# A change to a kernel

A Trainium2 kernel in raw Bass. Each change is traced through the code before it is run; then its result is given, and at the end why.

## The inputs

The reference program's inputs, by name, type and shape:

~~~text
L0_attn_x: float32 [16, 256, 128]
L0_attn_w_qkv: float32 [128, 384]
L0_attn_b_qkv: float32 [384]
L0_attn_w_out: float32 [128, 128]
L0_attn_b_out: float32 [128]
L0_attn_w1_rpe: float32 [1, 32]
L0_attn_b1_rpe: float32 [32]
L0_attn_w2_rpe: float32 [32, 16]
L0_attn_b2_rpe: float32 [16]
L0_ffn_router_weight: float32 [8, 128]
L0_ffn_router_bias: float32 [8]
L0_ffn_gate_up_proj: float32 [8, 128, 512]
L0_ffn_gate_up_bias: float32 [8, 512]
L0_ffn_down_proj: float32 [8, 256, 128]
L0_ffn_down_bias: float32 [8, 128]
L1_attn_qk_w: float32 [128, 256]
L1_attn_qk_b: float32 [256]
L1_attn_v_w: float32 [128, 128]
L1_attn_cproj_w: float32 [128, 128]
L1_attn_resid_gain: float32 [1, 16, 1, 1]
L1_attn_skip_gain: float32 [1, 16, 1, 1]
L1_attn_centre_gain: float32 [1, 16, 1, 1]
L1_ffn_W: float32 [128, 128]
L1_ffn_b: float32 [128]
L1_ffn_V_r: float32 [128, 32]
L1_ffn_C: float32 [128, 32]
~~~

## The kernel

This version passes the check below. Parts that the changes do not touch are left out, as marked.

~~~python
from contextlib import ExitStack
import concourse.bass as bass
from concourse import mybir
ALU = mybir.AluOpType
ACT = mybir.ActivationFunctionType
F32 = mybir.dt.float32
BF16 = mybir.dt.bfloat16
U32 = mybir.dt.uint32
I32 = mybir.dt.int32
AX = mybir.AxisListType
P = 128
B, T, D = 16, 256, 128
H, HD = 16, 8
Q4 = 4
NT = B * T // P
E, I = 8, 256
TOPK = 2
G = 8
SLOT_TILES = NT * TOPK + E
BIASES = 5 * E + 1
FLIGHT = 8
SPARE = FLIGHT * P
# ... lines 23 to 28 left out
PARTS = 3
# ... lines 30 to 33 left out
MROW = 96
REL = 512
TAB = 384
C_EYE, C_MA, C_MB = 0, P, 2 * P
# ... lines 38 to 46 left out
PAIR_OF_MINUS_ONES = float.fromhex("-0x1.017f00p+0")
class Step:
    def __init__(self, k, J=0, period=3, count=B):
        self.k, self.J, self.period, self.count = k, J, period, count
    def n(self, d=0):
        return self.k + d + self.period * self.J
    def turn(self, d=0):
        return (self.k + d) // self.period + self.J
    def has(self, d=0):
        return 0 <= self.k + d < self.count
    def buf(self, d=0):
        return (self.k + d) % self.period
class Shared:
    pass
def build(nc, x_in, w_qkv, b_qkv, w_out, b_out, w1_rpe, b1_rpe, w2_rpe, b2_rpe, router_w, router_b,
          gu_w, gu_b, down_w, down_b, qk_w, qk_b, v_w, cproj_w, resid, skip, centre, f_w, f_b, f_v, f_c,
          consts, rel, out):
    with ExitStack() as ctx:
# ... lines 65 to 75 left out
        v.ps = ctx.enter_context(nc.psum_tensor("ps", [P, 8, 512], F32))
        v.x = sb("x", [P, NT, D])
        v.rows = sb("rows", [P, NT, D + 2])
        v.gate = v.rows[:, :, 0:D]
        v.xnT = sb("xnT", [P, NT * P])
        v.probs = sb("probs", [P, 8, 1024])
        v.qs = sb("qs", [P, 3, H, T], BF16)
        v.ks = sb("ks", [P, 3, H, T], BF16)
# ... lines 84 to 104 left out
        v.feff = sb("feff", [P, D])
        v.onesb = sb("onesb", [P, P], BF16)
# ... lines 107 to 119 left out
        v.on = sb("on", [P, T])
# ... lines 121 to 123 left out
        v.stat = sb("stat", [P, 4, NT])
        v.eps = sb("eps", [P, 1])
        v.wgu = v.qs[:, 1:3].rearrange("p b h t -> p (b h t)").bitcast(F32).rearrange("p (e n) -> p e n", e=E)
        v.wdn = v.ks[:, 1].rearrange("p h t -> p (h t)").bitcast(F32).rearrange("p (e c n) -> p e c n", e=E, c=2)
        v.biases = v.tabA[:].rearrange("p h u -> p (h u)")[:, 0:BIASES * P]
        v.w_load, v.b_zero, v.b_load = sem("ex_weights"), sem("ex_bias_zero"), sem("ex_biases")
        v.squares = v.probs[:, 6:8, :].rearrange("p a b -> p (a b)").rearrange("p (t d) -> p t d", d=D)
# ... lines 131 to 134 left out
        v.bias3_d = nc.dram_tensor("bias3_d", (PARTS, BIASES, P), BF16, kind="Internal")
        v.slots_in = nc.dram_tensor("slots_in", (SLOT_TILES * P, D + 2), F32, kind="Internal")
        v.mixed = nc.dram_tensor("mixed", (SPARE + TOPK * B * T, D), F32, kind="Internal")
# ... lines 138 to 145 stand in the diff
    at = [0]
    def take(n, rows=P):
        at[0] += n
# ... lines 149 to 160 left out
    zero = take(D + 2)
# ... lines 162 to 166 left out
    eye = cst[:, C_EYE:C_EYE + P]
# ... lines 168 to 186 left out
    tr, trc, lg = sem("su_tr"), sem("su_trc"), sem("su_lg")
# ... lines 188 to 192 left out
    with nc.Block() as block:
        def small_weights(dve):
            dve.wait_ge(small_mm, 1)
            nc.vector.tensor_scalar(v.cols[:, 0:1], ps[:, 2, 0:1], QSCALE, None, ALU.mult).then_inc(small_cp, 1)
            nc.vector.tensor_copy(v.cols[:, 1:3], ps[:, 2, 1:3]).then_inc(small_cp, 1)
            nc.vector.tensor_scalar(v.cols[:, 3:4], ps[:, 2, 3:4], QSCALE, None, ALU.mult).then_inc(small_cp, 1)
# ... lines 199 to 202 left out
            nc.vector.tensor_copy(bvb, v.cols[:, 2:3].broadcast_to([P, P])).then_inc(small_cp, 1)
            dve.wait_ge(small_mm, 2)
            nc.vector.tensor_copy(v.bo[:], ps[:, 3, 0:P]).then_inc(small_cp, 1)
            nc.vector.tensor_copy(v.feff[:], ps[:, 3, P:2 * P]).then_inc(small_cp, 1)
            nc.vector.memset(ones128, 1.0).then_inc(small_cp, 1)
        def routing(dve, meanwhile):
            L, cand, one1, L2, one2, both, ew = (rt[:, k] for k in range(7))
            m1, m2, rk, gap = (small[:, NT * k:NT * k + NT] for k in range(4))
            cnt, tiles, ends = (small[:, 4 * NT + E * k:4 * NT + E * k + E] for k in range(3))
# ... lines 212 to 225 left out
            dve.wait_ge(lg, G)
# ... lines 227 to 231 left out
            nc.vector.tensor_tensor(both, one1, one2, ALU.add).then_inc(chosen, 1)
# ... lines 233 to 266 left out
        def _(sp):
# ... lines 268 to 313 left out
            sp.dma_start(v.slots_in[:, :].rearrange("(t p) d -> p t d", p=P),
                         zero.unsqueeze(1).broadcast_to([P, SLOT_TILES, D + 2])).then_inc(eb_load, 16)
# ... lines 316 to 319 left out
        def _(pool):
            for buf in range(3):
                nc.gpsimd.memset(v.qs[:, buf].bitcast(F32), 0.0).then_inc(zeroed, 1)
                nc.gpsimd.memset(v.ks[:, buf].bitcast(F32), 0.0).then_inc(zeroed, 1)
            nc.gpsimd.memset(v.vpad[:], 0.0).then_inc(zeroed, 1)
            nc.gpsimd.memset(v.onespad[:], 0.0).then_inc(zeroed, 1)
            pool.wait_ge(zeroed, 8)
            for i in range(4):
                nc.gpsimd.memset(v.onespad[:, i, 8 * i:8 * i + 8], 1.0).then_inc(zeroed, 1)
            pool.wait_ge(zeroed, 12)
            nc.gpsimd.memset(v.ks[MROW:P].rearrange("p b h t -> p (b h t)").bitcast(F32), PAIR_OF_MINUS_ONES).then_inc(zeroed, 1)
        @block.vector
        def _(dve):
            nc.vector.memset(v.eps[:], EPS).then_inc(ln, 1)
            nc.vector.memset(zero, 0.0).then_inc(eb_parts, 1)
            nc.vector.memset(v.ones[:], 1.0).then_inc(copied, 1)
            nc.vector.memset(v.onesb[:], 1.0).then_inc(copied, 1)
# ... lines 337 to 340 left out
            nc.vector.tensor_scalar(hid[0:RPE, :], relb, rpc[:, 0:1], rpc[:, 1:2], ALU.mult, ALU.add).then_inc(hidden, 1)
# ... lines 342 to 346 left out
            nc.vector.tensor_copy(v.eyeb[:], eye).then_inc(copied, 1)
# ... lines 348 to 364 left out
            nc.vector.tensor_copy(rowsp[:, 5, :].rearrange("p (h d) -> p h d", d=HD),
                                  gains[0:1, 0, :].unsqueeze(2).broadcast_to([1, H, HD])).then_inc(copied, 1)
# ... lines 367 to 382 left out
        def _(act):
            act.wait_ge(router_mm, 1)
            nc.scalar.activation(v.rwT[:], ps[:, 3, 0:E], ACT.Copy).then_inc(router_cp, 1)
            def transposed(groups):
                for g in groups:
                    act.wait_ge(tr, g + 1)
                    nc.scalar.activation(xnT[:, 512 * g:512 * g + 512], ps[:, 4 + g % 2, :], ACT.Copy).then_inc(trc, 1)
            layernorm_square(nc, act, v, ln, sq, 0)
            layernorm_root(nc, act, v, ln, rs, 0)
            transposed(range(0, 2))
            layernorm_square(nc, act, v, ln, sq, 1)
            transposed(range(2, 3))
            layernorm_root(nc, act, v, ln, rs, 1)
            transposed(range(3, G))
            for k in range(2 * NB):
                act.wait_ge(tab_mm, k + 1)
                n = k % NB
                nc.scalar.activation(tabs[k // NB][:, 512 * n:512 * n + 512], ps[:, 4 + k % 3, :], ACT.Copy).then_inc(tab_cp, 1)
                if k == 2 * NB - 8:
                    act.wait_ge(chosen, 3)
                    ew, gap = rt[:, 6], small[:, 3 * NT:4 * NT]
                    nc.scalar.activation(ew, ew, ACT.Exp).then_inc(ex, 1)
                    nc.scalar.activation(gap, gap, ACT.Exp).then_inc(ex, 1)
        @block.tensor
        def _(pe):
# ... lines 408 to 420 left out
            for g in range(G + 1):
                if g < G:
# ... lines 423 to 425 left out
                    for c in range(4):
                        mm = nc.tensor.transpose(ps[:, 4 + g % 2, P * c:P * c + P], gate[:, 4 * g + c, :], eye)
                    mm.then_inc(tr, 1)
                if g >= 1:
                    pe.wait_ge(trc, g)
                    for t in range(4 * g - 4, 4 * g):
                        mm = nc.tensor.matmul(ps[:, 7, E * t:E * t + E], xnT[:, P * t:P * t + P], v.rwT[:],
# ... lines 433 to 456 left out
def layernorm_vector(nc, dve, v, ln, sq, rs, x_load, half):
# ... lines 458 to 462 left out
    nc.vector.tensor_reduce(s, xh, AX.X, ALU.add).then_inc(ln, 1)
    dve.wait_ge(ln, n + 1)
    nc.vector.tensor_scalar(m, s, 1.0 / D, None, ALU.mult).then_inc(ln, 1)
    dve.wait_ge(ln, n + 2)
    nc.vector.tensor_tensor(gh, xh, m.unsqueeze(2).broadcast_to([P, 16, D]), ALU.subtract).then_inc(ln, 1)
    dve.wait_ge(sq, half + 1)
    nc.vector.tensor_reduce(var, v.squares, AX.X, ALU.add).then_inc(ln, 1)
    dve.wait_ge(rs, half + 1)
    nc.vector.reciprocal(r, r).then_inc(ln, 1)
    dve.wait_ge(ln, n + 5)
    nc.vector.tensor_tensor(gh, gh, r.unsqueeze(2).broadcast_to([P, 16, D]), ALU.mult).then_inc(ln, 1)
def layernorm_square(nc, act, v, ln, sq, half):
    act.wait_ge(ln, 6 * half + 4)
    nc.scalar.activation(v.squares, v.gate[:, 16 * half:16 * half + 16, :], ACT.Square).then_inc(sq, 1)
def layernorm_root(nc, act, v, ln, rs, half):
    a = slice(16 * half, 16 * half + 16)
    act.wait_ge(ln, 6 * half + 5)
    nc.scalar.activation(v.stat[:, 2, a], v.stat[:, 1, a], ACT.Sqrt, bias=v.eps[:, 0:1], scale=1.0 / D).then_inc(rs, 1)
def pipeline(eng, body, first, loop, rounds, last, period, count):
    for k in range(first, loop):
        body(Step(k, 0, period, count))
    with eng.Fori(0, rounds) as J:
        for r in range(period):
            body(Step(loop + r, J, period, count))
    for k in range(loop + period * rounds, last + 1):
        body(Step(k, 0, period, count))
def experts(nc, v):
    sem = v.sem
    ps, cst, wgu, wdn, biases = v.ps, v.cst, v.wgu, v.wdn, v.biases
    eye = cst[:, C_EYE:C_EYE + P]
    at = [0]
# ... lines 494 to 501 left out
    onesb = v.onesb[:]
# ... lines 503 to 516 left out
    with nc.Block() as block:
        @block.sync
        def _(sp):
            def body(s):
                if s.has(1):
                    b = s.buf(1)
                    if s.has(-7):
                        done = 2 * (s.n(-7) + 1)
                        sp.wait_ge(y_evac, done if isinstance(done, int) else sp.snap(sp.to_reg(done)))
                    sp.dma_start(xg[:, b, :], v.slots_in[bass.ds(s.n(1) * P, P), :]).then_inc(x_load[b], 16)
            run(sp, body)
        @block.tensor
        def _(pe):
# ... lines 530 to 535 left out
            def body(s):
                if s.has():
                    e = expert(s, 0)
                if s.has(1):
                    b = s.buf(1)
                    pe.wait_ge(x_load[b], 16 * (s.turn(1) + 1))
                    if s.has(-1):
                        pe.wait_ge(x_evac, s.n(-1) + 1)
                    nc.tensor.transpose(ps[:, 2 + b % 2, 0:P], xg[:, b, 0:D], eye).then_inc(x_full, 1)
# ... lines 545 to 555 left out
                if s.has(-2):
# ... lines 557 to 560 left out
                    for c in range(2):
                        mm = nc.tensor.transpose(ps[:, 4 + b, P * c:P * c + P], ac[:, b, P * c:P * c + P], eye)
                    mm.then_inc(a_full, 1)
# ... lines 564 to 576 left out
        def _(act):
            def body(s):
                if s.has(1):
                    b = s.buf(1) % 2
                    act.wait_ge(x_full, s.n(1) + 1)
                    if s.has(-1):
                        act.wait_ge(gu_full, s.n(-1) + 1)
                    nc.scalar.activation(xgT[:, b, :], ps[:, 2 + b, 0:P], ACT.Copy).then_inc(x_evac, 1)
                if s.has(-2):
                    b = s.buf(-2) % 2
                    act.wait_ge(a_full, s.n(-2) + 1)
                    if s.has(-4):
                        act.wait_ge(dn_full, s.n(-4) + 1)
                    nc.scalar.activation(acT[:, b, :], ps[:, 4 + b, 0:I], ACT.Copy).then_inc(a_evac, 1)
                if s.has():
                    b = s.buf() % 2
                    act.wait_ge(clipped, 2 * s.n() + 1)
                    if s.has(-2):
                        act.wait_ge(glu, s.n(-2) + 1)
                    nc.scalar.activation(sg[:, b, :], gt[:, b, :], ACT.Sigmoid, scale=ALPHA).then_inc(sig, 1)
            run(act, body)
        @block.vector
        def _(dve):
            def body(s):
# ... lines 601 to 617 left out
                if s.has(-3):
                    dve.wait_ge(dn_full, s.n(-3) + 1)
                    if s.has(-7):
                        dve.wait_ge(y_store[s.buf(-7) % 4], 16 * (2 * s.turn(-7) + s.buf(-7) // 4 + 1))
# ... lines 622 to 628 left out
        def _(pool):
            def body(s):
                if s.has(-4):
                    pool.wait_ge(y_evac, 2 * (s.n(-4) + 1))
                if s.has():
                    b = s.buf() % 2
                    pool.wait_ge(sig, s.n() + 1)
                    if s.has(-2):
                        pool.wait_ge(a_done, s.n(-2) + 1)
                    nc.gpsimd.tensor_tensor(gl[:, b, :], gt[:, b, :], sg[:, b, :], ALU.mult).then_inc(glu, 1)
                if s.has(-4):
                    b = s.buf(-4)
                    nc.gpsimd.indirect_dma_start(v.mixed[:, :], bass.IndirectOffsetOnAxis(ap=rows[:, b:b + 1], axis=0),
                                                 yo[:, b % 4, :], None).then_inc(y_store[b % 4], 16)
            run(pool, body)
            for b in range(4):
                pool.wait_ge(y_store[b], 16 * (SLOT_TILES // 4))
def middle(nc, v):
    sem = v.sem
    ps, gate, x, xnT, cst, stat = v.ps, v.gate, v.x, v.xnT, v.cst, v.stat
    eye = cst[:, C_EYE:C_EYE + P]
    fb = v.biases[:, 5 * E * P:BIASES * P]
    flat = v.probs[:].rearrange("p a b -> p (a b)")
    ys = flat[:, 0:4096].rearrange("p (g k n) -> p g k n", g=4, k=TOPK)
    sgm = flat[:, 4096:5120].rearrange("p (g n) -> p g n", g=2)
    bst = flat[:, 5120:5168].rearrange("p (g t k) -> p g t k", g=2, t=4)
    mv = flat[:, 5168:5200].rearrange("p (g t k) -> p g t k", g=2, t=8)
    got = [sem(f"mi_loaded{i}") for i in range(4)]
    cleared = sem("mi_stacks_cleared")
    mix, s1 = sem("mi_mix"), sem("mi_sigmoid")
    scaled = sem("mi_scaled")
    res, nrm = sem("mi_residual"), sem("mi_normalise")
    sqt, fin = sem("mi_sqrt"), sem("mi_scale_and_shift")
    RES = 10
    tr, trc, fm, s2, gd = sem("mi_tr"), sem("mi_trc"), sem("mi_ffn"), sem("mi_ffn_sigmoid"), sem("mi_gate")
    def tiles(a, g):
# ... lines 665 to 799 stand in the diff
        self.order = [("A", 0), ("A", 1), ("A", 2)]
        for j in range(count - 3):
            self.order += [("B", j), ("A", j + 3)]
        self.order += [("B", j) for j in range(count - 3, count)]
    def exists(self, k, kind):
        return 0 <= (k if kind == "A" else k - 1) < B
    def slot(self, k, pos):
        return (len(self.order) * k + pos) % 3
    def before(self, k, pos):
        n = len(self.order) * k + pos - 3
        while n >= 0:
            kk, p = divmod(n, len(self.order))
            kind, j = self.order[p]
            if self.exists(kk, kind):
# ... lines 814 to 820 stand in the diff
    cst, vpad, onespad, cols, xb, cum = v.cst, v.vpad, v.onespad, v.cols, v.xb, v.cum
    qkf, qkr, qk3, mx, mres, m3, mT = v.qkf, v.qkr, v.qk3, v.mx, v.mres, v.m3, v.mT
    rden, on, yt, eyeb, maskA, maskB = v.rden, v.on, v.yt, v.eyeb, v.maskA, v.maskB
# ... lines 824 to 828 left out
    def sem(name):
        return v.sem(f"l{layer}_{name}")
    full = {"A": sem("a_full"), "B": sem("b_full")}
    used = {"A": sem("a_used"), "B": sem("b_used")}
    exp_done = sem("exp_done") if layer == 0 else used["B"]
# ... lines 834 to 841 left out
    s1_done, r1_done, s2_done, s3_done = sem("s1"), sem("r1"), sem("s2"), sem("s3")
# ... lines 843 to 850 left out
        labelled = sem("labelled")
    else:
        e_full, e_evac, shaped = sem("e_full"), sem("e_evac"), sem("shaped")
# ... lines 854 to 859 stand in the diff
    LOOP = 3
    MISC = ["QK", "V", "E", "Y", "M"] if layer else ["QK", "V", "Y", "M"]
    LAG = {"QK": 1, "V": 0, "E": -2, "Y": -2, "M": 0}
# ... lines 863 to 866 left out
    def misc_free(eng, s, use):
        at = MISC.index(use)
        for back in range(0, -3, -1):
            for m in reversed(MISC[:at] if back == 0 else MISC):
                if s.has(back + LAG[m]):
                    eng.wait_ge(EVAC[m], COUNT[m] * (s.n(back + LAG[m]) + 1))
                    return
    def heads_of(kind, j):
        if layer == 0:
            return range(4 * (j // 2), 4 * (j // 2) + 4), j % 2, T
        if j < 4:
# ... lines 878 to 884 stand in the diff
            def ahead(*counts):
                return [c if isinstance(c, int) else sp.snap(sp.to_reg(c)) for c in counts]
            def stacks(s):
                b = s.buf(1)
                first, second, third, stored, scored = ahead(
                    s.n(1) + 1, s.n(1) + 1, s.n(1) + 1, 16 * PART_DMAS * (s.turn(1) + 1), NU * (s.n(-2) + 1))
                for c, made, wait in ((0, s1_done, first), (1, s2_done, second), (2, s3_done, third)):
                    sp.wait_ge(made, wait)
                    for a in range(2):
                        rows = PART_ROWS[a][c]
                        sp.dma_start(v.parts_d[b, a, rows].rearrange("r p t -> p r t"),
                                     qk3[:, a, c, :].unsqueeze(1).broadcast_to([P, PARTS - c, T])
                                     ).then_inc(part_st[b], 16)
                sp.wait_ge(part_st[b], stored)
                if s.has(-2):
                    sp.wait_ge(full["B"], scored)
                for a, stack in ((0, qs), (1, ks)):
                    sp.dma_start(stack[0:QROWS, b].rearrange("r h t -> r (h t)"),
                                 v.parts_d[b, a].rearrange("r (d h) t -> (r d) (h t)", d=HD)).then_inc(stack_ld[b], 16)
            def maxima(s):
# ... lines 905 to 907 left out
                sp.dma_start(qs[MROW:MROW + PARTS, b].rearrange("c h (u p) -> c (h u) p", p=P), mT[:]
                             ).then_inc(max_ld[b], 16)
            def body(s):
                if s.has(1):
# ... lines 912 to 917 stand in the diff
                sp.dma_start(v.wgu, v.gu_w.rearrange("e h n -> h e n")).then_inc(v.w_load, 16)
                sp.dma_start(v.wdn, v.down_w.rearrange("e (c i) h -> i e c h", c=2)).then_inc(v.w_load, 16)
                sp.wait_ge(v.b_zero, 1)
# ... lines 921 to 923 left out
            for b in range(3):
                uses = len(range(b, B, 3))
# ... lines 926 to 928 left out
        def rest_one(eng, ops, s):
            eng.wait_ge(s1_done, s.n(1) + 1)
            ops.tensor_tensor(qkr[:], qkf[:], qk3[:, :, 0, :], ALU.subtract).then_inc(r1_done, 1)
        def rest_two(eng, ops, s):
            eng.wait_ge(s2_done, s.n(1) + 1)
            ops.tensor_tensor(qk3[:, :, 2, :], qkr[:], qk3[:, :, 1, :], ALU.subtract).then_inc(s3_done, 1)
        def add_tiles(pool, s, g):
# ... lines 936 to 938 left out
            nc.gpsimd.tensor_tensor(later, later, second, ALU.add).then_inc(added, 1)
        def parts_gpsimd(pool, s):
# ... lines 941 to 945 left out
            nc.gpsimd.tensor_tensor(m3[:, 0], m, nothing, ALU.add).then_inc(max_parts, 1)
# ... lines 947 to 949 left out
            nc.gpsimd.tensor_tensor(m3[:, 1], mres[:], nothing, ALU.add).then_inc(max_parts, 1)
            pool.wait_ge(max_parts, n + 3)
            nc.gpsimd.tensor_tensor(m3[:, 2], mres[:], m3[:, 1], ALU.subtract).then_inc(max_parts, 1)
        @block.gpsimd
        def _(pool):
            if layer == 0:
                for k in range(TOPK):
                    if k:
                        pool.wait_ge(sorted_in, 16 * NT)
                    nc.gpsimd.tensor_copy(v.rows[:, :, D:D + 1], v.rowid[:, k].unsqueeze(2)).then_inc(labelled, 1)
                    nc.gpsimd.tensor_copy(v.rows[:, :, D + 1:D + 2], v.wt[:, k].unsqueeze(2)).then_inc(labelled, 1)
                    pool.wait_ge(labelled, 2 * (k + 1))
                    for t in range(NT):
                        nc.gpsimd.indirect_dma_start(v.slots_in[:, :],
                                                     bass.IndirectOffsetOnAxis(ap=v.place[:, k, t:t + 1], axis=0),
                                                     v.rows[:, t, :], None).then_inc(sorted_in, 16)
                pool.wait_ge(sorted_in, 16 * TOPK * NT)
            def body(s):
                if layer and s.has(-2):
                    for g in range(GROUPS):
                        add_tiles(pool, s, g)
                if s.has(1) and (layer or s.k >= LOOP):
                    rest_one(pool, nc.gpsimd, s)
# ... lines 973 to 978 stand in the diff
            def maximum(s, j, slot):
                heads, t, w = heads_of("A", j)
                dve.wait_ge(full["A"], NU * s.n() + j + 1)
# ... lines 982 to 984 left out
            def add_bias(s, j, slot):
                heads, c, _ = heads_of("B", j)
                off = P * (1 - c)
                dve.wait_ge(full["B"], NU * s.n(-1) + j + 1)
                if s.has(-2):
                    dve.wait_ge(pv_done, NU * s.n(-2) + j + 1)
                nc.vector.tensor_tensor(probs[:, j, :].rearrange("p (h n) -> p h n", n=T),
                                        ring[:, slot].rearrange("p (h n) -> p h n", n=T),
                                        v.tabB[:, heads[0]:heads[0] + 4, off:off + T], ALU.add).then_inc(used["B"], 1)
            def divide(s):
# ... lines 995 to 998 left out
                nc.vector.reciprocal(rden[:], od[:, T:2 * T]).then_inc(rd_done, 1)
# ... lines 1000 to 1002 left out
                if layer == 0:
                    nc.vector.tensor_tensor(on[:], od[:, 0:T], rden[:], ALU.mult).then_inc(on_done, 1)
                else:
                    nc.vector.scalar_tensor_tensor(on[:], od[:, 0:T], cols[:, 5:6], rden[:], ALU.mult, ALU.mult
                                                   ).then_inc(on_done, 1)
            def add_shape(s):
# ... lines 1009 to 1011 left out
                nc.vector.tensor_tensor_scan(cum[:], v.onesT[:], misc[:, T:2 * T], 0.0, ALU.mult, ALU.add).then_inc(e_evac, 1)
                nc.vector.tensor_tensor(on[:], misc[:, 0:T], on[:], ALU.add).then_inc(e_evac, 1)
                dve.wait_ge(e_evac, n + 2)
                nc.vector.tensor_tensor(cum[:], cum[:], v.share, ALU.mult).then_inc(shaped, 1)
                dve.wait_ge(shaped, n + 1)
                nc.vector.tensor_tensor(on[:], on[:], cum[:], ALU.add).then_inc(shaped, 1)
# ... lines 1018 to 1030 left out
            def project(s):
# ... lines 1032 to 1035 left out
                if layer == 0:
                    if s.k == 2:
                        dve.wait_ge(sorted_in, 16 * TOPK * NT)
                    nc.vector.tensor_tensor(g, o, v.bo[:].unsqueeze(1).broadcast_to([P, 2, D]), ALU.add).then_inc(y_evac, 1)
                else:
                    xt = x[:, bass.ds(s.n(-2) * 2, 2), :]
                    if s.has(-3):
                        dve.wait_ge(out_st[s.buf(-3)], 16 * (s.turn(-3) + 1))
                    nc.vector.tensor_tensor(y, o, g, ALU.mult).then_inc(y_evac, 1)
                    dve.wait_ge(y_evac, s.n(-2) + 1)
                    nc.vector.tensor_tensor(y, xt, y, ALU.add).then_inc(fin_done, 1)
            def body(s):
                if layer == 0 and s.k == 0:
                    rest_one(dve, nc.vector, s)
                    rest_two(dve, nc.vector, s)
                for pos, (kind, j) in enumerate(U.order):
                    if layer == 0 and pos == 1 and s.has(-2):
                        divide(s)
                    if U.exists(s.k, kind):
                        (maximum if kind == "A" else add_bias if layer == 0 else lambda *a: None)(s, j, U.slot(s.k, pos))
                    if kind == "A" and j == NU - 1 and s.has() and (layer or s.k < LOOP):
                        maximum_parts(s)
                    if layer and pos == 4 and s.has(-2):
                        divide(s)
                    if layer and pos == 7 and s.has(-2):
                        add_shape(s)
                    if layer == 0 and s.has(1):
                        if pos == 1 and s.k < LOOP and s.k != 0:
                            rest_one(dve, nc.vector, s)
                        if pos == 4 and s.k < LOOP and s.k != 0:
                            rest_two(dve, nc.vector, s)
                    if pos == PROJECT and s.has(-2):
                        project(s)
# ... lines 1069 to 1074 stand in the diff
            def parts_one(s):
                act.wait_ge(qk_full, s.n(1) + 1)
                if s.has():
                    act.wait_ge(s3_done, s.n() + 1)
                nc.scalar.activation(qkf[:, 0], misc[:, 0:T], ACT.Identity, bias=cols[:, bq:bq + 1], scale=QSCALE
                                     ).then_inc(qk_evac, 1)
                nc.scalar.activation(qkf[:, 1], misc[:, T:2 * T], ACT.Identity, bias=cols[:, bk:bk + 1]
                                     ).then_inc(qk_evac, 1)
                act.wait_ge(qk_evac, 2 * (s.n(1) + 1))
                if s.has():
                    act.wait_ge(part_st[s.buf()], 16 * PART_DMAS * (s.turn() + 1))
                nc.scalar.activation(qk3[:, :, 0, :], qkf[:], ACT.Copy).then_inc(s1_done, 1)
            def parts_two(s):
                act.wait_ge(r1_done, s.n(1) + 1)
                nc.scalar.activation(qk3[:, :, 1, :], qkr[:], ACT.Copy).then_inc(s2_done, 1)
            def values(s):
# ... lines 1091 to 1096 left out
                for c in range(2):
                    nc.scalar.activation(dst[:, 4 * c:4 * c + 4, :, 0:HD],
                                               pv[:, c, :].rearrange("p (q i d) -> p q i d", q=4, i=4), ACT.Copy
                                         ).then_inc(v_evac, 1)
            def max_rows(s):
                act.wait_ge(mt_full, s.n() + 1)
                if s.has(-1):
                    act.wait_ge(max_ld[s.buf(-1)], 16 * (s.turn(-1) + 1))
                nc.scalar.activation(mT[:], misc[0:PARTS * 2 * H, 0:P // 2].bitcast(BF16), ACT.Copy).then_inc(mt_evac, 1)
            def exponential(s, j, slot):
                if layer == 0:
                    act.wait_ge(used["B"], NU * s.n(-1) + j + 1)
                    nc.scalar.activation(probs[:, j, :], probs[:, j, :], ACT.Exp).then_inc(exp_done, 1)
                else:
                    act.wait_ge(full["B"], NU * s.n(-1) + j + 1)
# ... lines 1112 to 1119 left out
            def body(s):
                if s.has():
                    if s.has(-1):
                        act.wait_ge(v_full, s.n(-1) + 1)
                    nc.scalar.activation(xb[:], xnT[:, bass.ds(s.n() * T, T)], ACT.Copy).then_inc(xb_done, 1)
                if s.k == 0:
                    parts_one(s)
                    parts_two(s)
                for pos, (kind, j) in enumerate(U.order):
                    if kind == "B" and U.exists(s.k, kind):
                        exponential(s, j, U.slot(s.k, pos))
                    if pos == 1 and s.has(1) and s.k != 0:
                        parts_one(s)
                    if pos == 4 and s.has(1) and s.k != 0:
                        parts_two(s)
                    if pos == 4 and s.has():
                        values(s)
                if layer and s.has(-2):
# ... lines 1138 to 1143 stand in the diff
            def batch_tokens(s, d):
                return xnT[:, bass.ds(s.n(d) * T, T)]
            def slot_free(s, pos):
                former = U.before(s.k, pos)
                if former:
                    kind, j, back = former
                    pe.wait_ge(used[kind], NU * s.n(back - (kind == "B")) + j + 1)
            def first_pass(s, pos, j):
                b, o = s.buf(), ring[:, U.slot(s.k, pos)]
                heads, t, w = heads_of("A", j)
                if j == 0:
                    pe.wait_ge(stack_ld[b], 16 * STACK_DMAS * (s.turn() + 1))
                slot_free(s, pos)
                for n, h in enumerate(heads):
                    last = n == len(heads) - 1
                    q = qs[0:MROW, b, h, P * t:P * t + P]
                    at = o[:, w * n:w * n + w]
                    if layer == 0:
                        if n % 2 == 0:
                            off = P * (1 - t)
                            nc.tensor.matmul(o[:, T * n:T * n + 2 * T], eyeb[:], v.tabA[:, h:h + 2, off:off + T],
                                             start=True, stop=False, skip_group_check=True)
                        mm = nc.tensor.matmul(at, q, ks[0:MROW, b, h, :], start=False, stop=True, skip_group_check=True)
                    elif w == T:
                        if n % 2 == 0:
                            diagonal = o[:, T * n:T * n + 2 * T].rearrange("p (h t) -> p h t", t=T)[:, :, P:T]
                            nc.tensor.matmul(diagonal, eyeb[:], maskA[:].unsqueeze(1).broadcast_to([P, 2, P]),
                                             start=True, stop=False, skip_group_check=True)
                        mm = nc.tensor.matmul(at, q, ks[0:MROW, b, h, :], start=False, stop=True, skip_group_check=True)
                    else:
# ... lines 1174 to 1176 left out
                        mm = nc.tensor.matmul(at, q, ks[0:MROW, b, h, 0:P], start=False, stop=True, skip_group_check=True)
                    if last:
                        mm.then_inc(full["A"], 1)
            def second_pass(s, pos, j):
                b, o = s.buf(-1), ring[:, U.slot(s.k, pos)]
                heads, c, w = heads_of("B", j)
                if j == 0:
                    pe.wait_ge(max_ld[b], 16 * (s.turn(-1) + 1))
                slot_free(s, pos)
                for n, h in enumerate(heads):
                    k = ks[0:MROW + PARTS, b, h, P * c:P * c + P]
                    at = o[:, w * n:w * n + w]
                    if layer == 0:
                        mm = nc.tensor.matmul(at, k, qs[0:MROW + PARTS, b, h, :], start=(n % 2 == 0), stop=True, skip_group_check=True)
                    elif w == T:
# ... lines 1192 to 1195 left out
                        mm = nc.tensor.matmul(at, k, qs[0:MROW + PARTS, b, h, :], start=False, stop=True, skip_group_check=True)
                    else:
# ... lines 1198 to 1200 left out
                        mm = nc.tensor.matmul(at, k, qs[0:MROW + PARTS, b, h, P:T], start=False, stop=True, skip_group_check=True)
                    if n == len(heads) - 1:
                        mm.then_inc(full["B"], 1)
            def values(s, d, j):
# ... lines 1205 to 1212 left out
                for what in range(2 if layer == 0 else 1):
                    for n, h in enumerate(heads):
                        i, q = h // 4, h % 4
                        lhs = vpad[:, b, 4 * c + q, 32 * i:32 * i + 32] if what == 0 else onespad[:, i, :]
                        mm = nc.tensor.matmul(od[32 * q:32 * q + 32, T * what + t0:T * what + T], lhs,
                                              probs[:, j, w * n:w * n + w], start=(j == 0 and what == 0 and i == 0),
                                              stop=(j == NU - 1), skip_group_check=True)
                mm.then_inc(pv_done, 1)
            def sums(s, g):
                pe.wait_ge(added, GROUPS * s.n(-2) + g + 1)
                for q in range(4):
                    mm = nc.tensor.matmul(od[32 * q:32 * q + 32, T:2 * T], onespad[:, g, :], probs[:, g, T * q:T * q + T],
                                          start=False, stop=(g == GROUPS - 1), skip_group_check=True)
                mm.then_inc(sum_done, 1)
            def projections(s):
                misc_free(pe, s, "QK")
                for a in range(2):
                    mm = nc.tensor.matmul(misc[:, T * a:T * a + T], wqk[:, a, :], batch_tokens(s, 1), start=True, stop=True)
                mm.then_inc(qk_full, 1)
            def body(s):
# ... lines 1233 to 1240 left out
                for pos, (kind, j) in enumerate(U.order):
# ... lines 1242 to 1245 left out
                    if pos == 4 and s.has():
# ... lines 1247 to 1249 left out
                        for c in range(2):
                            mm = nc.tensor.matmul(misc[:, P * c:P * c + P], xb[:, P * c:P * c + P], w,
                                                  start=True, stop=True)
                        mm.then_inc(v_full, 1)
# ... lines 1254 to 1258 left out
                    if pos == PROJECT and s.has(-2):
# ... lines 1260 to 1264 left out
                        for c in range(2):
                            mm = nc.tensor.matmul(misc[:, D * c:D * c + D], on[:, P * c:P * c + P], wo[:],
                                                  start=True, stop=True)
                        mm.then_inc(y_full, 1)
                    if U.exists(s.k, kind):
                        (first_pass if kind == "A" else second_pass)(s, pos, j)
                    if kind == "B" and j >= 3 and j % 2 and j - 2 < LATE and s.has(-1):
# ... lines 1272 to 1275 left out
                            sums(s, g)
                if s.has():
                    misc_free(pe, s, "M")
# ... lines 1279 to 1284 stand in the diff
        'L0_ffn_gate_up_proj', 'L0_ffn_gate_up_bias', 'L0_ffn_down_proj', 'L0_ffn_down_bias', 'L1_attn_qk_w',
        'L1_attn_qk_b', 'L1_attn_v_w', 'L1_attn_cproj_w', 'L1_attn_resid_gain', 'L1_attn_skip_gain',
        'L1_attn_centre_gain', 'L1_ffn_W', 'L1_ffn_b', 'L1_ffn_V_r', 'L1_ffn_C']
def _constants():
# ... lines 1289 to 1302 left out
    c[:, C_ROWS:C_SPARE] = SPARE + P * np.arange(NT)[None, :] + p
# ... lines 1304 to 1327 left out
~~~

## The check

Each version is built for the chip and then run in the instruction-level simulator with its race detector on. The run must end, and the outputs must be finite and agree with the reference within bounds. A version can fail by a data race, a semaphore race, a deadlock, NaN or inf, wrong values, a read of memory that it has not written, or a refusal by the build. The simulator fills memory that was never written with NaN and refuses most reads of bytes that still belong to an earlier tile.

## Change 1, to the kernel above

~~~diff
--- before.py
+++ after.py
@@ -138,8 +138,7 @@
         setup(nc, v)
         attention(nc, v, 0)
         experts(nc, v)
-        middle(nc, v)
-        attention(nc, v, 1)
+        attention(nc, v, 1, middle(nc, v))
 def setup(nc, v):
     sem = v.sem
     ps, cst, x, gate, xnT = v.ps, v.cst, v.x, v.gate, v.xnT
@@ -665,135 +664,138 @@
         return a[:, 4 * g:4 * g + 4, :]
     def four(a):
         return a.rearrange("p (t d) -> p t d", d=D)
-    with nc.Block() as block:
-        @block.sync
-        def _(sp):
-            for g in range(G):
-                if g >= 4:
-                    sp.wait_ge(res, RES * (g - 4) + 2)
-                for k in range(TOPK):
-                    first = SPARE + B * T * k + 4 * P * g
-                    sp.dma_start(four(ys[:, g % 4, k]),
-                                 v.mixed[first:first + 4 * P, :].rearrange("(c p) d -> p c d", p=P)).then_inc(got[g % 4], 16)
-        @block.gpsimd
-        def _(pool):
-            for g in range(G + 1):
-                if g in (5, 6):
-                    nc.gpsimd.memset(v.qs[:, g - 4].bitcast(F32), 0.0).then_inc(cleared, 1)
-                if g == 7:
-                    nc.gpsimd.memset(v.ks[:, 1].bitcast(F32), 0.0).then_inc(cleared, 1)
-                if g < G:
-                    y, z = ys[:, g % 4, 0], ys[:, g % 4, 1]
-                    pool.wait_ge(got[g % 4], 32 * (g // 4 + 1))
-                    nc.gpsimd.tensor_tensor(y, y, z, ALU.add).then_inc(mix, 1)
-                if g >= 1:
-                    y, z = ys[:, (g - 1) % 4, 0], ys[:, (g - 1) % 4, 1]
-                    pool.wait_ge(s1, g)
-                    nc.gpsimd.tensor_tensor(z, y, sgm[:, (g - 1) % 2], ALU.mult).then_inc(scaled, 1)
-            pool.wait_ge(cleared, 3)
-            pool.wait_ge(scaled, G)
-            nc.gpsimd.memset(v.ks[MROW:P, 1].bitcast(F32), PAIR_OF_MINUS_ONES).then_inc(cleared, 1)
-        @block.vector
-        def _(dve):
-            def residual(g):
-                n = RES * g
-                z = four(ys[:, g % 4, 1])
-                dve.wait_ge(scaled, g + 1)
-                nc.vector.tensor_tensor(z, z, tiles(gate, g), ALU.mult).then_inc(res, 1)
-                dve.wait_ge(res, n + 1)
-                nc.vector.tensor_tensor(tiles(x, g), tiles(x, g), z, ALU.add).then_inc(res, 1)
-            def moments(g):
-                n = RES * g + 2
-                dve.wait_ge(res, n)
-                for c in range(4):
-                    nc.vector.bn_stats(bst[:, g % 2, c, :], x[:, 4 * g + c, :]).then_inc(res, 1)
-                dve.wait_ge(res, n + 4)
-                if g >= 4:
-                    dve.wait_ge(sqt, g // 2 - 1)
-                for c in range(4):
-                    nc.vector.bn_aggr(mv[:, g // 2 % 2, 4 * (g % 2) + c, :], bst[:, g % 2, c, :]).then_inc(res, 1)
-            def scale_and_shift(k):
-                r, m = stat[:, 2, 8 * k:8 * k + 8], stat[:, 3, 8 * k:8 * k + 8]
-                dve.wait_ge(sqt, k + 1)
-                nc.vector.reciprocal(r, r).then_inc(fin, 1)
-                dve.wait_ge(fin, 2 * k + 1)
-                nc.vector.scalar_tensor_tensor(m, mv[:, k % 2, :, 0], -1.0, r, ALU.mult, ALU.mult).then_inc(fin, 1)
-            def silu(g):
-                dve.wait_ge(s2, g + 1)
-                nc.vector.tensor_tensor(tiles(gate, g), four(ps[:, 4 + g % 4, :]), tiles(gate, g), ALU.mult).then_inc(gd, 1)
-            for k in range(G // 2 + 1):
-                if k < G // 2:
-                    for g in (2 * k, 2 * k + 1):
-                        residual(g)
-                        moments(g)
-                if k >= 1:
-                    silu(2 * k - 2)
-                    silu(2 * k - 1)
-                if k < G // 2:
-                    scale_and_shift(k)
-        @block.scalar
-        def _(act):
-            def mixture_sigmoid(g):
-                act.wait_ge(mix, g + 1)
-                if g >= 2:
-                    act.wait_ge(scaled, g - 1)
-                nc.scalar.activation(sgm[:, g % 2], ys[:, g % 4, 0], ACT.Sigmoid).then_inc(s1, 1)
-            def root(k):
-                act.wait_ge(res, RES * (2 * k + 2))
-                nc.scalar.activation(stat[:, 2, 8 * k:8 * k + 8], mv[:, k % 2, :, 1], ACT.Sqrt, bias=v.eps[:, 0:1]
-                                     ).then_inc(sqt, 1)
-            def normalise(g):
-                act.wait_ge(fin, 2 * (g // 2 + 1))
-                for c in range(4):
-                    t = 4 * g + c
-                    nc.scalar.activation(gate[:, t, :], x[:, t, :], ACT.Identity, bias=stat[:, 3, t:t + 1],
-                                         scale=stat[:, 2, t:t + 1]).then_inc(nrm, 1)
-            def transposed(g):
-                act.wait_ge(tr, g + 1)
-                nc.scalar.activation(xnT[:, 512 * g:512 * g + 512], ps[:, g % 4, :], ACT.Copy).then_inc(trc, 1)
-            def ffn_sigmoid(g):
-                act.wait_ge(fm, g + 1)
-                nc.scalar.activation(tiles(gate, g), four(ps[:, 4 + g % 4, :]), ACT.Sigmoid).then_inc(s2, 1)
-            for k in range(-1, G // 2 + 1):
-                pair = (2 * k, 2 * k + 1)
-                if k + 1 < G // 2:
-                    for g in pair:
-                        mixture_sigmoid(g + 2)
-                if k >= 1:
-                    for g in pair:
-                        ffn_sigmoid(g - 2)
-                if 0 <= k < G // 2:
-                    root(k)
-                    for g in pair:
-                        normalise(g)
-                    for g in pair:
-                        transposed(g)
-        @block.tensor
-        def _(pe):
-            def turn(g):
-                pe.wait_ge(nrm, 4 * (g + 1))
-                if g >= 4:
-                    pe.wait_ge(trc, g - 3)
-                for c in range(4):
-                    mm = nc.tensor.transpose(ps[:, g % 4, P * c:P * c + P], gate[:, 4 * g + c, :], eye)
-                mm.then_inc(tr, 1)
-            def product(g):
-                pe.wait_ge(trc, g + 1)
-                if g >= 4:
-                    pe.wait_ge(gd, g - 3)
-                nc.tensor.matmul(ps[:, 4 + g % 4, :], v.onesb[:], fb.unsqueeze(1).broadcast_to([P, 4, D]),
-                                 start=True, stop=False, skip_group_check=True)
-                for c in range(4):
-                    t = 4 * g + c
-                    o = ps[:, 4 + g % 4, D * c:D * c + D]
-                    mm = nc.tensor.matmul(o, xnT[:, P * t:P * t + P], v.feff[:], start=False, stop=True,
-                                          skip_group_check=True)
-                mm.then_inc(fm, 1)
-            for k in range(G // 2):
-                turn(2 * k)
-                turn(2 * k + 1)
-                product(2 * k)
-                product(2 * k + 1)
+    def sync(sp):
+        for g in range(G):
+            if g >= 4:
+                sp.wait_ge(res, RES * (g - 4) + 2)
+            for k in range(TOPK):
+                first = SPARE + B * T * k + 4 * P * g
+                sp.dma_start(four(ys[:, g % 4, k]),
+                             v.mixed[first:first + 4 * P, :].rearrange("(c p) d -> p c d", p=P)).then_inc(got[g % 4], 16)
+    def gpsimd(pool):
+        for g in range(G + 1):
+            if g in (5, 6):
+                nc.gpsimd.memset(v.qs[:, g - 4].bitcast(F32), 0.0).then_inc(cleared, 1)
+            if g == 7:
+                nc.gpsimd.memset(v.ks[:, 1].bitcast(F32), 0.0).then_inc(cleared, 1)
+            if g < G:
+                y, z = ys[:, g % 4, 0], ys[:, g % 4, 1]
+                pool.wait_ge(got[g % 4], 32 * (g // 4 + 1))
+                nc.gpsimd.tensor_tensor(y, y, z, ALU.add).then_inc(mix, 1)
+            if g >= 1:
+                y, z = ys[:, (g - 1) % 4, 0], ys[:, (g - 1) % 4, 1]
+                pool.wait_ge(s1, g)
+                nc.gpsimd.tensor_tensor(z, y, sgm[:, (g - 1) % 2], ALU.mult).then_inc(scaled, 1)
+        pool.wait_ge(cleared, 3)
+        pool.wait_ge(scaled, G)
+        nc.gpsimd.memset(v.ks[MROW:P, 1].bitcast(F32), PAIR_OF_MINUS_ONES).then_inc(cleared, 1)
+    def vector(dve):
+        def residual(g):
+            n = RES * g
+            z = four(ys[:, g % 4, 1])
+            dve.wait_ge(scaled, g + 1)
+            nc.vector.tensor_tensor(z, z, tiles(gate, g), ALU.mult).then_inc(res, 1)
+            dve.wait_ge(res, n + 1)
+            nc.vector.tensor_tensor(tiles(x, g), tiles(x, g), z, ALU.add).then_inc(res, 1)
+        def moments(g):
+            n = RES * g + 2
+            dve.wait_ge(res, n)
+            for c in range(4):
+                nc.vector.bn_stats(bst[:, g % 2, c, :], x[:, 4 * g + c, :]).then_inc(res, 1)
+            dve.wait_ge(res, n + 4)
+            if g >= 4:
+                dve.wait_ge(sqt, g // 2 - 1)
+            for c in range(4):
+                nc.vector.bn_aggr(mv[:, g // 2 % 2, 4 * (g % 2) + c, :], bst[:, g % 2, c, :]).then_inc(res, 1)
+        def scale_and_shift(k):
+            r, m = stat[:, 2, 8 * k:8 * k + 8], stat[:, 3, 8 * k:8 * k + 8]
+            dve.wait_ge(sqt, k + 1)
+            nc.vector.reciprocal(r, r).then_inc(fin, 1)
+            dve.wait_ge(fin, 2 * k + 1)
+            nc.vector.scalar_tensor_tensor(m, mv[:, k % 2, :, 0], -1.0, r, ALU.mult, ALU.mult).then_inc(fin, 1)
+        def silu(g):
+            dve.wait_ge(s2, g + 1)
+            nc.vector.tensor_tensor(tiles(gate, g), four(ps[:, 3 + g % 4, :]), tiles(gate, g), ALU.mult).then_inc(gd, 1)
+        for k in range(G // 2 + 1):
+            if k < G // 2:
+                for g in (2 * k, 2 * k + 1):
+                    residual(g)
+                    moments(g)
+            if k >= 1:
+                silu(2 * k - 2)
+                silu(2 * k - 1)
+            if k < G // 2:
+                scale_and_shift(k)
+    def scalar(act, parts_one, parts_two):
+        def mixture_sigmoid(g):
+            act.wait_ge(mix, g + 1)
+            if g >= 2:
+                act.wait_ge(scaled, g - 1)
+            nc.scalar.activation(sgm[:, g % 2], ys[:, g % 4, 0], ACT.Sigmoid).then_inc(s1, 1)
+        def root(k):
+            act.wait_ge(res, RES * (2 * k + 2))
+            nc.scalar.activation(stat[:, 2, 8 * k:8 * k + 8], mv[:, k % 2, :, 1], ACT.Sqrt, bias=v.eps[:, 0:1]
+                                 ).then_inc(sqt, 1)
+        def normalise(g):
+            act.wait_ge(fin, 2 * (g // 2 + 1))
+            for c in range(4):
+                t = 4 * g + c
+                nc.scalar.activation(gate[:, t, :], x[:, t, :], ACT.Identity, bias=stat[:, 3, t:t + 1],
+                                     scale=stat[:, 2, t:t + 1]).then_inc(nrm, 1)
+        def transposed(g):
+            act.wait_ge(tr, g + 1)
+            nc.scalar.activation(xnT[:, 512 * g:512 * g + 512], ps[:, g % 3, :], ACT.Copy).then_inc(trc, 1)
+        def ffn_sigmoid(g):
+            act.wait_ge(fm, g + 1)
+            nc.scalar.activation(tiles(gate, g), four(ps[:, 3 + g % 4, :]), ACT.Sigmoid).then_inc(s2, 1)
+        for k in range(-1, G // 2 + 1):
+            pair = (2 * k, 2 * k + 1)
+            if k + 1 < G // 2:
+                for g in pair:
+                    mixture_sigmoid(g + 2)
+            if k >= 1:
+                for g in pair:
+                    ffn_sigmoid(g - 2)
+            if 0 <= k < G // 2:
+                root(k)
+                for g in pair:
+                    normalise(g)
+                for g in pair:
+                    transposed(g)
+                if k == 2:
+                    parts_one()
+                if k == 3:
+                    parts_two()
+    def tensor(pe, projections):
+        def turn(g):
+            pe.wait_ge(nrm, 4 * (g + 1))
+            if g >= 3:
+                pe.wait_ge(trc, g - 2)
+            for c in range(4):
+                mm = nc.tensor.transpose(ps[:, g % 3, P * c:P * c + P], gate[:, 4 * g + c, :], eye)
+            mm.then_inc(tr, 1)
+        def product(g):
+            pe.wait_ge(trc, g + 1)
+            if g >= 4:
+                pe.wait_ge(gd, g - 3)
+            nc.tensor.matmul(ps[:, 3 + g % 4, :], v.onesb[:], fb.unsqueeze(1).broadcast_to([P, 4, D]),
+                             start=True, stop=False, skip_group_check=True)
+            for c in range(4):
+                t = 4 * g + c
+                o = ps[:, 3 + g % 4, D * c:D * c + D]
+                mm = nc.tensor.matmul(o, xnT[:, P * t:P * t + P], v.feff[:], start=False, stop=True,
+                                      skip_group_check=True)
+            mm.then_inc(fm, 1)
+        for k in range(G // 2):
+            turn(2 * k)
+            turn(2 * k + 1)
+            product(2 * k)
+            product(2 * k + 1)
+            if k == 1:
+                projections()
+        pe.wait_ge(gd, G)
+    v.transposed, v.cleared = trc, cleared
+    return sync, gpsimd, vector, scalar, tensor
 class Units:
     def __init__(self, count):
         self.count = count
@@ -814,7 +816,7 @@
                 return kind, j, kk - k
             n -= 3
         return None
-def attention(nc, v, layer):
+def attention(nc, v, layer, ahead_of=None):
     U = Units(8 if layer == 0 else 6)
     NU = U.count
     ps, x, gate, xnT, probs, qs, ks = v.ps, v.x, v.gate, v.xnT, v.probs, v.qs, v.ks
@@ -854,6 +856,7 @@
         fin_done = sem("fin")
         out_st = [sem(f"out_st{i}") for i in range(3)]
     STACK_DMAS = 2
+    first = Step(-1, 0, 3, B)
     LATE = 2 if layer else 6
     PROJECT = 10 if layer else 11
     GROUPS = 4
@@ -878,7 +881,7 @@
             return range(4 * j, 4 * j + 4), (1 if kind == "A" else 0), T
         return range(8 * (j - 4), 8 * (j - 4) + 8), (0 if kind == "A" else 1), P
     def emit(eng, body):
-        pipeline(eng, body, -1, LOOP, 4, B + 1, 3, B)
+        pipeline(eng, body, 0 if layer else -1, LOOP, 4, B + 1, 3, B)
     with nc.Block() as block:
         @block.sync
         def _(sp):
@@ -912,6 +915,10 @@
                     stacks(s)
                 if s.has():
                     maxima(s)
+            if layer:
+                ahead_of[0](sp)
+                body(first)
+                sp.wait_ge(v.cleared, 4)
             emit(sp, body)
             if layer == 0:
                 sp.wait_ge(full["B"], NU * (B - 1))
@@ -973,6 +980,10 @@
                     rest_two(pool, nc.gpsimd, s)
                 if layer == 0 and s.has() and s.k >= LOOP:
                     parts_gpsimd(pool, s)
+            if layer:
+                ahead_of[1](pool)
+                pool.wait_ge(v.cleared, 4)
+                body(first)
             emit(pool, body)
         @block.vector
         def _(dve):
@@ -1069,6 +1080,8 @@
                 if layer == 0 and s.k == B:
                     dve.wait_ge(full["A"], NU * B)
                     nc.vector.memset(v.biases.bitcast(F32), 0.0).then_inc(v.b_zero, 1)
+            if layer:
+                ahead_of[2](dve)
             emit(dve, body)
         @block.scalar
         def _(act):
@@ -1138,6 +1151,9 @@
                     store(s)
                 if s.has():
                     max_rows(s)
+            if layer:
+                ahead_of[3](act, lambda: parts_one(first), lambda: parts_two(first))
+                act.wait_ge(v.transposed, G)
             emit(act, body)
         @block.tensor
         def _(pe):
@@ -1279,6 +1295,8 @@
                     pe.wait_ge(max_parts, 4 * (s.n() + 1))
                     nc.tensor.transpose(misc[0:PARTS * 2 * H, 0:P // 2].bitcast(BF16),
                                         m3[:].rearrange("p c h t -> p (c h t)"), eyeb[:]).then_inc(mt_full, 1)
+            if layer:
+                ahead_of[4](pe, lambda: projections(first))
             emit(pe, body)
 _INS = ['L0_attn_x', 'L0_attn_w_qkv', 'L0_attn_b_qkv', 'L0_attn_w_out', 'L0_attn_b_out', 'L0_attn_w1_rpe',
         'L0_attn_b1_rpe', 'L0_attn_w2_rpe', 'L0_attn_b2_rpe', 'L0_ffn_router_weight', 'L0_ffn_router_bias',
~~~

### Trace

**1. The hunks in order.**
- Top level: `attention(nc, v, 1, middle(nc, v))` replaces two calls.
- `middle`: five closures replace its own `nc.Block()`. Transposes move from banks `g % 4` to `g % 3` (0 to 2) and products from `4 + g % 4` to `3 + g % 4` (3 to 6). `trc` waits change for g >= 3. Callbacks `projections`, `parts_one`, `parts_two` are added, then `pe.wait_ge(gd, G)` and the exports `v.transposed`, `v.cleared`.
- `attention`: parameter `ahead_of`, `first = Step(-1, 0, 3, B)`, and `emit` starts at 0 for layer 1.
- Sync: loads, `body(first)`, wait cleared 4. Pool: middle, wait cleared 4, `body(first)`. DVE: middle. ACT: middle with parts, wait trc 8. PE: middle with projections.

**2. Is the work of k = -1 preserved for layer 1?** Numbers for `first`: n(1) = 0, turn(1) = 0, buf(1) = 0, has() and has(-2) false. `U.exists(-1, ...)` is false for both kinds. SP does `stacks`, Pool does rest_one and rest_two; both call `body(first)`. ACT's printed body at -1 does only parts_one and parts_two. DVE's printed body at -1 has nothing for layer 1, since its rest calls need layer 0. PE gets projections; lines 1233 to 1240 and 1242 to 1245 are left out. No printed piece is lost or doubled.

**3. Do three transpose banks suffice?** `turn(3)` writes bank 0, last filled by turn(0), and waits `trc >= 1`, the copy of g = 0. `turn(5)` uses bank 2 and waits trc 3, the copy of g = 2. `turn(7)` uses bank 1, waits trc 5, the copy of g = 4. ACT reads `ps[:, g % 3, :]` with the same index. Each reuse is covered exactly.

**4. Do the product banks agree?** Products 0 to 3 use banks 3, 4, 5, 6; product(4) returns to bank 3 and waits `gd >= 1`; product(7) uses bank 6 after gd 4. `ffn_sigmoid` and `silu` both read `3 + g % 4`. ACT and DVE reads of one bank are ordered by s2. The bias matmul with start=True clears its own bank only, and no other group is open there. Bank 7 is untouched by middle.

**5. Is the early projection's input ready?** It reads `xnT[:, 0:256]`, written by the g = 0 copy. It is issued after product(3), which waited `trc >= 4`. `misc_free` at -1 tests has(0) with back = -1 and LAG 1 only as has(-1 + 1) on k = -1, that is index -1: false, so nothing is waited for. If misc is bank 7, nobody else uses it here. The lines that define misc, ring and od are left out. Ring holds three slots of 1024 fp32, two banks each, and od and misc use 512 columns each, which fills eight banks; the setting of the new indices fits misc at 7.

**6. Can the five queues block each other?** Possible cycle: ACT parts_two waits `r1_done`, and Pool gives it only after all of middle.
- Pool's last middle waits are `s1 >= 8`, `cleared >= 3` and `scaled >= 8`. ACT's mixture_sigmoid(6) and (7) run at k = 2, before `parts_one()`.
- sigmoid(7) needs mix 8, hence loads of g = 7, which SP issues after `res >= 32`, DVE's residual(3). Those come at DVE k = 1.
- parts_one needs `qk_full >= 1`. PE issues projections after product(3), before turn(4), so it needs only trc 4, from ACT k = 1.
- Pool then clears, waits cleared 4, sees s1_done 1, raises r1_done. ACT at k = 3 runs root, normalise, copies of 6 and 7, then parts_two. DVE never waits for Pool's later work beyond scaled 8.
- ACT k = 4 gives s2 7 and 8, DVE gives gd 8, PE goes on. No cycle.

**7. SP and the first stack.** SP's middle ends with loads of g = 7. `stacks(first)` waits s1_done, s2_done, s3_done at 1 and stores parts; its scored value is -12 but `s.has(-2)` is false. It loads `qs[0:QROWS, 0]` and `ks[0:QROWS, 0]`. Experts' weights lie in qs buffers 1, 2 and ks buffer 1, so Pool's memsets touch different buffers. Then `sp.wait_ge(v.cleared, 4)` precedes every load into buffers 1 and 2, and maxima too.

**8. PE reading cleared rows.** `second_pass` reads `ks[0:MROW + PARTS, 1]`, including the -1 pairs from Pool's last memset. PE waits `stack_ld[1]` and `max_ld[1]`, whose DMAs SP issued after cleared 4. That chain orders the memset before the matmul.

**9. Steady step 0 after the early parts.** ACT body at k = 0 copies xb after trc 8, then parts_one waits qk_full 2, s3_done 1 and part_st[0] complete before overwriting qk3. Pool's rest_two in body(first) gives s3_done 1. PE's next QK projection waits the QK evacuation count for n(0), that is 2 increments of qk_evac if the left-out tables say so; parts_one makes exactly two.

**10. Ring banks against middle's readers, now that the block barrier is gone.** `slot_free` at k = 0 returns None for the first three units, so nothing there protects banks 0 to 5. Banks 0 to 2: product(7) waited `trc >= 8`. Banks 3 to 6: `pe.wait_ge(gd, G)` follows DVE's last read, and each silu followed its s2. The first ring or od write is ordered after all reads.

**11. probs.** Middle keeps ys, sgm, bst, mv in probs, and layer 1's exponential writes probs at k = 1. ACT waited `res >= 80`, covering residual, bn_stats and bn_aggr; `fin >= 8`, covering the mv reads. Pool's reads of ys and sgm end with scaled 8, which DVE waited for before those res increments. SP's loads were waited for by Pool. All are finished before ACT proceeds.

**12. gate and x.** DVE's project reads them at k = 2. The x updates are waited through res. silu's gate writes are covered by PE's gd 8, then `full["A"]`, which DVE waits for in maximum. ACT's normalise reads of x precede nrm, waited for by PE.

**13. Do qkf, qkr, qk3 share bytes with middle's live data?** Their allocation is left out. In layer 0 they are live beside tabA, probs and xnT, with gate being written by project, so overlap with those would already spoil values; feff and onesb outlive layer 0. The printed lines show no overlap with stat or x. wqk and cols for layer 1 have no printed loader in layer 1's block; setup's small_weights writes some of cols. Where wqk is loaded is not shown.

**14. Names and legality.** `first` in stacks is local to that function; `body(first)` sees attention's value. Closures get `sp`, `pool`, `dve`, `act`, `pe` as engines. Pool touches SBUF only, matching the PSUM page's rule. middle is called before attention's block, so v.cleared and v.transposed exist.

**15. Weighing.** No fault was found in printed lines. The riskiest new access is PE's first ring or od write into banks 3 to 6, which `pe.wait_ge(gd, G)` closes; next is the early misc write into bank 7, resting on an unseen definition. The forecast is a pass, with remaining risk in aliases that are not printed.

Verdict before the run: it passes the check (chance of passing: 86 in 100).

### Result

The version passed the check. It also gave the right result on a Trainium2 chip.

## Why change 1 passed

A near version failed with a data race:

~~~text
RaceCondition: Serialization hazard (Pool instruction with Q7 core 0 writing SBUF partitions 96-111 then Pool instruction with Q7 core 6 writing SBUF partitions 96-111): the earlier instruction is Pool instruction #329 and engine Pool is only synchronized with Pool instructions through #328 when the current instruction issues; two Q7 cores both reading, or both writing, the same 16 SBUF partitions at the same time can corrupt data and hang the Pool engine (seen on trn2 hardware). Make the Pool engine wait for the earlier instruction's completion before it issues the current one.
Earlier instruction:
[cut]
~~~

From that version to this one:

~~~diff
--- before.py
+++ after.py
@@ -983,4 +983,5 @@
             if layer:
                 ahead_of[1](pool)
+                pool.wait_ge(v.cleared, 4)
                 body(first)
             emit(pool, body)
~~~

The delicate place is the seam on Pool. `middle` ends with `nc.gpsimd.memset(v.ks[MROW:P, 1].bitcast(F32), PAIR_OF_MINUS_ONES)`. `MROW` is 96, so this operand starts at partition 96 and core 0 writes 96 to 111. The next Pool compute is in `body(first)`, likely `rest_one`, whose `qkr[:]` write would start at partition 0 and give 96 to 111 to core 6.

`pool.wait_ge(v.cleared, 4)` holds that instruction until the fourth `cleared` increment, which is the memset's own completion.

The near version lacks only this line. Its message names core 0 then core 6 writing partitions 96-111, with Pool synchronized only through #328 while the earlier write is #329. This fits `pool.wait_ge(cleared, 3)` and `pool.wait_ge(scaled, G)`, which cover everything before the memset but not the memset. `eng.wait_ge(s1_done, s.n(1) + 1)` does not help, because ACT's conversion never depends on `cleared`. SP's own wait on `cleared` does not hold Pool.

Before the change, the memset was the last Pool instruction of `middle`'s `nc.Block()`, and the block's end stood between it and layer 1.

The deciding rule is the message's, with cores counted from the start partition. The Trainium skill's GPSIMD page adds that consecutive Pool instructions are no barrier between cores.

The trace in hindsight. The forecast was right. Steps 3, 4 and 10 carry the PSUM side: `trc` 1, 3, 5, the `gd` waits and `pe.wait_ge(gd, G)` all recount. Step 6 mentions Pool's wait on `cleared` 4 but only tests for a cycle, and step 14 checks only that Pool stays in SBUF. No step asks which core writes partitions 96 to 111 on each side of that wait, so the riskiest pair was missed. Steps 5, 9 and 13 rested on left-out lines: the place of `misc`, the evacuation counts, the allocation of `qkf`, `qkr`, `qk3` and the loading of `wqk`. The pass settles these as far as the check goes, and the chip run gave the right result.

To carry over. When removing a block boundary makes two Pool compute instructions neighbours and their operands start at different partitions, recount which core touches each 16 partitions. Then find the Pool wait or explicit drain that covers the earlier instruction.
